# State-space mixing, cross-attention and routed expert feed-forward over 2048 tokens

A Trainium2 kernel in raw Bass, and a series of changes to it. Each change is traced through the code, then its result is given.

The kernel runs four stages in sequence, each with its own block of queues for sync, gpsimd, scalar, vector and tensor: `before_attention`, `attention`, `route_and_share` and `experts`. The first stage scans the input, normalises 16 tiles and builds keys and values; its function `slots` gives the engines that call it the same order of work, slot by slot. `attention` walks four chunks of 512 queries and four pairs of heads, `route_and_share` transposes the tokens, computes the shared expert and the router and scatters the rows, and `experts` runs the routed products. Many matrix operands are split into a rounded high part and a remainder, both `F32R`, and sums are gathered in PSUM banks that are reused in turn. Semaphores order the engines and the DMA transfers: each producer increments one, and each consumer waits for a count, often worked out from its unit, tile or chunk number.

## The inputs

The reference program's inputs, by name, type and shape:

~~~text
x: float32 [1, 2048, 256]
ctx_1024: float32 [1, 1601, 256]
L0_attn_W_in: float32 [256, 256]
L0_attn_b_in: float32 [256]
L0_attn_log_A: float32 [16, 16]
L0_attn_B_p: float32 [16, 16]
L0_attn_C_p: float32 [16, 16]
L0_attn_W_out: float32 [256, 256]
L0_attn_b_out: float32 [256]
L0_attn_gamma: float32 [256]
L0_attn_beta: float32 [256]
L0_xattn_Wq: float32 [256, 512]
L0_xattn_Wk: float32 [256, 512]
L0_xattn_Wv: float32 [256, 512]
L0_xattn_Wo: float32 [512, 256]
L0_xattn_bo: float32 [256]
L0_ffn_router_w: float32 [16, 256]
L0_ffn_gate_up_proj: float32 [16, 256, 512]
L0_ffn_down_proj: float32 [16, 256, 256]
L0_ffn_shared_gate_w: float32 [1024, 256]
L0_ffn_shared_up_w: float32 [1024, 256]
L0_ffn_shared_down_w: float32 [256, 1024]
~~~

## The kernel

This version passes the check below. Parts that the changes do not touch are left out, as marked.

~~~python
from contextlib import ExitStack
import concourse.bass as bass
from concourse import mybir
F32 = mybir.dt.float32
F32R = mybir.dt.float32r
I32 = mybir.dt.int32
ALU = mybir.AluOpType
ACT = mybir.ActivationFunctionType
AX = mybir.AxisListType
P = 128
S, D = 2048, 256
TILES = S // P
DK = D // P
KEYS = 1601
KEYS_PAD = 1602
KT = (KEYS + P - 1) // P
LAST = KEYS - (KT - 1) * P
HEADS, DH = 8, 64
HID = HEADS * DH
PAIRS = HEADS // 2
QC = 512
CHUNKS = S // QC
QT = QC // P
EPS = 1e-5
TILE_U = 2 * QT
KC = [(0, 402), (402, 400), (802, 400), (1202, 400)]
def before_attention(nc, io, mem):
    K1, K2, V, ident = mem["K1"], mem["K2"], mem["V"], mem["ident"]
    with ExitStack() as ctx:
        def sb(name, shape, dt=F32):
            return ctx.enter_context(nc.sbuf_tensor(name, shape, dt))
        def sem(name):
            return ctx.enter_context(nc.semaphore(name))
# ... lines 34 to 55 left out
        banks = [ctx.enter_context(nc.psum_tensor(f"bank_a{i}", [P, 512], F32)) for i in range(8)]
        d_x = [sem(f"d_xT{c}") for c in range(4)]
        d_win, d_rows = sem("d_win"), sem("d_rows")
        d_ident = sem("d_ident")
        d_ctx, d_wv = sem("d_ctx"), sem("d_wv")
        d_xring = [sem(f"d_xring{i}") for i in range(2)]
        d_dup, d_dup0 = sem("d_dup"), sem("d_dup0")
        d_x1 = sem("d_x1")
        d_x1T = [sem(f"d_x1T{i}") for i in range(2)]
        prep = sem("prep")
        a_exp = sem("a_exp")
        p_in, a_u, v_scan = sem("p_in"), sem("a_u"), sem("v_scan")
        p_out, v_z = sem("p_out"), sem("v_z")
        v_link = sem("v_link")
        v_mv1, v_mv2 = sem("v_mv1"), sem("v_mv2")
# ... lines 71 to 76 left out
        v_shift2, a_x1 = sem("v_shift2"), sem("a_x1")
        p_q0, a_q0, v_q0 = sem("p_q0"), sem("a_q0"), sem("v_q0")
        p_mx0, v_mx0, v_nm0 = sem("p_mx0"), sem("v_mx0"), sem("v_nm0")
        G = TILES // 4
        kunits = [(p, j) for p in range(PAIRS) for j in range(len(KC))]
        kv = ([("k", n) for n in range(4)] + [("v", n) for n in range(8)] + [("k", n) for n in range(4, 8)]
              + [u for n in range(4) for u in (("k", 8 + 2 * n), ("k", 9 + 2 * n), ("v", 8 + n))]
              + [("v", n) for n in range(12, KT)])
        PIECES = TILE_U * len(KC)
        THREE_FROM = 22
        def slots(out=None, key=None, val=None, norm_b=None, shifts=None, norm_c=None, tr=None, query=None, piece=None,
                  low=None):
            def do(f, n, end):
                if f and 0 <= n < end:
                    f(n)
            pieces = iter(range(PIECES))
            for t in range(len(kv) + 4):
                do(out, t, TILES)
                do(norm_b, t - 5, TILES)
                if t % 4 == 1:
                    do(shifts, (t - 9) // 4, G)
                do(norm_c, t - 10, TILES)
                do(tr, t - 12, TILES)
                if t == 16:
                    do(query, 0, 1)
                if t > 16:
                    do(piece, next(pieces, -1), PIECES)
                if t < len(kv):
                    kind, u = kv[t]
                    do(key if kind == "k" else val, u, 16)
                if t > 16:
                    do(piece, next(pieces, -1), PIECES)
                if t < len(kv) and kv[t][0] == "k":
                    do(low, kv[t][1], 16)
                if t >= THREE_FROM:
                    do(piece, next(pieces, -1), PIECES)
        block = ctx.enter_context(nc.Block())
        @block.sync
        def _(sp):
            sp.dma_start(w_in[:], io["w_inT"].rearrange("(k p) n -> p k n", p=P)).then_inc(d_win, 16)
            sp.dma_start(cols[:], io["cols"]).then_inc(d_win, 16)
            for c in range(4):
# ... lines 119 to 130 left out
            load_x(1)
            sp.dma_start(ident[:], io["ident"]).then_inc(d_ident, 16)
            sp.dma_start(wq0[:], io["wq"].rearrange("(k p) n -> p k n", p=P)[:, :, 0:P]).then_inc(d_ident, 16)
            def repeat_keys(p):
                sp.wait_ge(a_khi, 2 * len(KC) * (p + 1))
                for h in (2 * p, 2 * p + 1):
                    sp.dma_start(K1[DH:P, h, :].bitcast(F32), K1[0:DH, h, :].bitcast(F32)
                                 ).then_inc(d_dup if p else d_dup0, 16)
            def store_x1b(g):
                sp.wait_ge(g_x1b, g + 1)
                sp.dma_start(io["x1b"].rearrange("(t p) n -> p t n", p=P)[:, 4 * g:4 * g + 4, :],
                             z[:, 4 * g:4 * g + 4, :]).then_inc(d_x1, 16)
            repeat_keys(0)
            for g in (2, 3):
                sp.wait_ge(v_b, 4 * (g - 1))
                load_x(g)
            store_x1b(0)
            repeat_keys(1)
            for g in range(1, G):
                store_x1b(g)
            repeat_keys(2)
            repeat_keys(3)
            sp.wait_ge(d_x1, 16 * G)
            sp.wait_ge(d_dup, 16 * (HEADS - 2))
        @block.gpsimd
        def _(pool):
            pool.memset(mhalf[:], -0.5).then_inc(g_const, 1)
            pool.wait_ge(g_const, 1)
            pool.memset(K2[DH:DH + 1, :, :].bitcast(F32), 1.0).then_inc(g_const, 1)
            pool.wait_ge(g_const, 2)
# ... lines 161 to 190 left out
        def _(act):
# ... lines 192 to 210 left out
            def transposed(t):
# ... lines 212 to 216 left out
                if t >= QT + 2:
                    act.wait_ge(d_x1T[t % 2], 16 * ((t - QT) // 2))
                act.activation(x1Tb[:, t % 2], banks[t % 2][:, 0:D].rearrange("p (k n) -> p k n", k=DK),
                               ACT.Copy).then_inc(a_t, 1)
                act.wait_ge(a_t, t + 1)
                act.dma_start(io["x1T"].rearrange("(k p) n -> p k n", p=P)[:, :, t * P:(t + 1) * P],
                              x1Tb[:, t % 2]).then_inc(d_x1T[t % 2], 16)
            def norm_c(t):
                if t % 4 == 0:
                    act.wait_ge(v_shift2, t // 4 + 1)
                act.activation(z[:, t], z[:, t], ACT.Identity, bias=shift[:, t:t + 1], scale=rstd[:, 1, t:t + 1]
                               ).then_inc(a_x1, 1)
            def query_high(_):
                act.wait_ge(p_q0, 1)
                for h in range(2):
                    act.activation(Q1[0:DH, h], banks[2][DH * h:DH * h + DH, :], ACT.Copy).then_inc(a_q0, 1)
            slots(key=key_high, val=value, norm_c=norm_c, tr=transposed, query=query_high)
            act.wait_ge(d_x1T[0], 16 * (TILES - QT) // 2)
            act.wait_ge(d_x1T[1], 16 * (TILES - QT) // 2)
        @block.vector
        def _(dve):
            links = [0]
            def link(ins):
                links[0] += 1
                ins.then_inc(v_link, 1)
# ... lines 242 to 252 left out
            for n in range(8):
# ... lines 254 to 258 left out
                dve.tensor_tensor_scan(u, decay[:, 2, e:e + 1].to_broadcast([P, 512]), u,
                                       state[:, e, c * 512 - 1:c * 512] if c else 0.0,
                                       ALU.mult, ALU.add).then_inc(v_scan, 1)
            def key_low(n):
                p, j = kunits[n]
                k0, kn = KC[j]
                dve.wait_ge(a_khi, 2 * (n + 1))
                for h in range(2):
                    dve.tensor_tensor(K2[0:DH, 2 * p + h, k0:k0 + kn], banks[4 + n % 2][DH * h:DH * h + DH, 0:kn],
                                      K1[0:DH, 2 * p + h, k0:k0 + kn].bitcast(F32), ALU.subtract).then_inc(v_klo, 1)
            def norm_a(t):
                if t == 0:
                    dve.wait_ge(d_rows, 80)
# ... lines 272 to 275 left out
                dve.bn_aggr(mv[:, 0, t], stats[:, t % 4, 0, :]).then_inc(v_mv1, 1)
            def norm_b(t):
                if t % 4 == 0:
                    dve.wait_ge(g_rstd1, t // 4 + 1)
# ... lines 280 to 285 left out
                dve.bn_aggr(mv[:, 1, t], stats[:, t % 4, 1, :]).then_inc(v_mv2, 1)
            def shifts(g):
                dve.wait_ge(g_rstd2, g + 1)
                tiles = slice(4 * g, 4 * g + 4)
                dve.scalar_tensor_tensor(shift[:, tiles], mv[:, 1, tiles, 0], -1.0, rstd[:, 1, tiles], ALU.mult, ALU.mult
                                         ).then_inc(v_shift2, 1)
            def query_low(_):
                for h in range(2):
                    dve.wait_ge(a_q0, h + 1)
                    dve.tensor_tensor(Q1[DH:P, h], banks[2][DH * h:DH * h + DH, :], Q1[0:DH, h].bitcast(F32), ALU.subtract
                                      ).then_inc(v_q0, 1)
            def piece_maximum(n):
                dve.wait_ge(p_mx0, n + 1)
                u, j = n // len(KC), n % len(KC)
                dve.tensor_reduce(mxp[:, 0, u, j:j + 1], banks[2 + (n + 1) % 2][:, 0:KC[j][1]], AX.X, ALU.max
                                  ).then_inc(v_mx0, 1)
            slots(out=norm_a, low=key_low, norm_b=norm_b, shifts=shifts, query=query_low, piece=piece_maximum)
            dve.wait_ge(v_mx0, PIECES)
            dve.tensor_reduce(nm[:, 0], mxp[:, 0], AX.X, ALU.max, negate=True).then_inc(v_nm0, 1)
            dve.wait_ge(v_nm0, 1)
        @block.tensor
        def _(pe):
            for n in range(8):
# ... lines 309 to 320 left out
            def out_proj(t):
# ... lines 322 to 327 left out
                mm.then_inc(p_out, 1)
            def key(n):
                p, j = kunits[n]
                k0, kn = KC[j]
# ... lines 332 to 349 left out
            def transpose(t):
# ... lines 351 to 357 left out
                mm.then_inc(p_t, 1)
            def query(_):
                pe.wait_ge(a_t, QT)
                pe.wait_ge(v_z, TILES)
                for k in range(DK):
                    mm = pe.matmul(banks[2][:], wq0[:, k, :], x1T[:, k, :], start=(k == 0), stop=(k == DK - 1))
                mm.then_inc(p_q0, 1)
            def piece(n):
                u, j = n // len(KC), n % len(KC)
                h, i = u // QT, u % QT
                k0, kn = KC[j]
                if n == 0:
                    pe.wait_ge(v_q0, 2)
                    pe.wait_ge(d_dup0, 32)
                if n >= 2:
                    pe.wait_ge(v_mx0, n - 1)
# ... lines 374 to 376 left out
STEP_MX = 1 + 2 * QT * len(KC)
CHUNK_MISC = 2 * PAIRS + 2
G_ADDS = KT - 1
DIVS = 8
LAST_V = (3, 5, 7, 9, 11, 12)
SEED = 1
DIVIDE_AFTER = (2, 4, 6, 9, 12, 15, 18, 21)
OUTPUT_AT = (9, 11)
RESIDUAL_AFTER = [3 * (t - 1) for t in OUTPUT_AT]
RING = 4
def attention(nc, io, mem):
    K1, K2, V, ident = mem["K1"], mem["K2"], mem["V"], mem["ident"]
    x1T, mxp, nm = mem["x1T"], mem["mxp"], mem["nm"]
    with ExitStack() as ctx:
        def sb(name, shape, dt=F32):
            return ctx.enter_context(nc.sbuf_tensor(name, shape, dt))
        def sem(name):
            return ctx.enter_context(nc.semaphore(name))
# ... lines 395 to 413 left out
        st = [ctx.enter_context(nc.psum_tensor(f"st{i}", [P, 2 * QC], F32)) for i in range(2)]
        av = ctx.enter_context(nc.psum_tensor("av", [P, QC], F32))
        misc = ctx.enter_context(nc.psum_tensor("misc", [P, QC], F32))
        mx = [ctx.enter_context(nc.psum_tensor(f"mx{i}", [P, QC], F32)) for i in range(2)]
# ... lines 418 to 441 left out
        LAST_SUM_USE = CHUNKS * CHUNK_MISC
        def parity(p):
            return (p + 1) % 2
        block = ctx.enter_context(nc.Block())
        @block.sync
        def _(sp):
            def queries(F, par, n):
                sp.wait_ge(a_hi, (F + 1) * 2)
                sp.sem_inc(s_free, 1)
                if n:
                    sp.wait_ge(p_qk, SEED + (F - 1) * KT)
                sp.sem_inc(s_free, 1)
                sp.dma_start(Q2[0:DH, par].bitcast(F32), Q1[par][0:DH].bitcast(F32)).then_inc(d_q2[par], 16)
# ... lines 455 to 460 left out
            def store(c):
                sp.wait_ge(v_x2, (c + 1) * QT)
                sp.sem_inc(s_free, 1)
                sp.dma_start(io["x2"].rearrange("(t p) n -> p t n", p=P)[:, bass.ds(c * QT, QT), :], x1[:]).then_inc(d_x2, 16)
                sp.sem_inc(s_free, 1)
            def chunk(c, first, last):
                for p in range(PAIRS):
                    F = c * PAIRS + (p + 1)
                    maxima(c * PAIRS + p, p % 2)
                    if not (last and p == PAIRS - 1):
                        queries(F, parity(p), True)
                    if p == PAIRS - 2 and not last:
                        sp.wait_ge(p_q, (c + 1) * PAIRS)
                        sp.sem_inc(s_free, 1)
                        sp.sem_inc(s_free, 1)
                        sp.dma_start(x1T[:], io["x1T"].rearrange("(k p) n -> p k n", p=P)[:, :, bass.ds((c + 1) * QC, QC)]
                                     ).then_inc(d_x1Tc, 16)
                    if p == 1 and not first:
                        store(c - 1)
                        sp.wait_ge(d_x2, c * 16)
                        sp.sem_inc(s_free, 1)
                        sp.dma_start(x1[:], io["x1b"].rearrange("(t p) n -> p t n", p=P)[:, bass.ds(c * QT, QT), :]
                                     ).then_inc(d_x1c, 16)
            queries(0, 0, False)
            sp.dma_start(wq[:], io["wq"].rearrange("(k p) n -> p k n", p=P)).then_inc(d_wq, 16)
            sp.dma_start(wo[:], io["wo"].rearrange("(k p) n -> p k n", p=P)).then_inc(d_wo, 16)
            sp.dma_start(x1[:], io["x1b"].rearrange("(t p) n -> p t n", p=P)[:, 0:QT, :]).then_inc(d_x1c, 16)
            chunk(0, True, False)
            with sp.Fori(1, CHUNKS - 1) as c:
                chunk(c, False, False)
            chunk(CHUNKS - 1, False, True)
            sp.wait_ge(p_qk, SEED + (CHUNKS * PAIRS - 1) * KT)
            for c in range(CHUNKS - 1):
                sp.dma_start(mem["x2"][:, c * QT:(c + 1) * QT], io["x2"].rearrange("(t p) n -> p t n", p=P)[:, c * QT:(c + 1) * QT, :]
                             ).then_inc(mem["d_x2i"][c], 16)
            for i, name in enumerate(("s_gateT", "s_upT")):
                sp.dma_start(mem["uncut"][:, i], io[name].rearrange("(k p) n -> p k n", p=P)).then_inc(mem["d_gu"], 16)
        @block.gpsimd
        def _(pool):
            pool.sem_inc(g_add, G_ADDS)
            pool.memset(ones[:], 1.0).then_inc(g_ones, 1)
            pool.wait_ge(g_ones, 1)
            pool.memset(mhalf3[:], -0.5).then_inc(g_ones, 1)
            pool.wait_ge(g_ones, 2)
            pool.memset(eps3[:], EPS).then_inc(g_ones, 1)
            pool.wait_ge(g_ones, 3)
            def inverse(c):
                pool.wait_ge(v_mv3, (c + 1) * QT)
                pool.tensor_tensor(ve3[:], mv3[:, :, 1], eps3[:], ALU.add).then_inc(g_link3, 1)
                pool.wait_ge(g_link3, c + 1)
                pool.tensor_tensor(rstd3[:], ve3[:], mhalf3[:], ALU.pow).then_inc(g_rs3, 1)
                pool.wait_ge(g_rs3, c + 1)
            def chunk(c, first, last):
                for p in range(PAIRS):
                    shared = LAST_V if last and p == PAIRS - 1 else ()
                    for n, t in enumerate(t for t in range(1, KT) if t not in shared):
                        if p == 0 and t == KT - 1 and not first:
                            inverse(c - 1)
                        r = rows_of(t)
                        pool.wait_ge(a_probs, (c * PAIRS + p) * KT + (2 + t + 1))
                        if n == 0:
                            pool.wait_ge(p_sum, SEED + c * PAIRS + p)
                            so_far = probs[:, (p * KT) % RING]
                        else:
                            so_far = accG
                            pool.wait_ge(g_add, (c * PAIRS + p) * G_ADDS + (G_ADDS + n))
                        pool.tensor_tensor(accG[0:r], so_far[0:r], probs[0:r, (p * KT + t) % RING], ALU.add).then_inc(g_add, 1)
            chunk(0, True, False)
            with pool.Fori(1, CHUNKS - 1) as c:
                chunk(c, False, False)
            chunk(CHUNKS - 1, False, True)
        @block.scalar
        def _(act):
# ... lines 534 to 561 left out
            def chunk(c, first, last):
                for p in range(PAIRS):
                    ahead = not (last and p == PAIRS - 1)
                    F = c * PAIRS + (p + 1)
                    if ahead:
                        q_high(F, parity(p), 0, True)
                        q_high(F, parity(p), 1, True)
                    if p > 0:
                        copy_av(c, p - 1)
                    elif not first:
                        copy_av(c - 1, PAIRS - 1)
                    for t in range(KT):
                        exp(c, p, t)
# ... lines 575 to 581 left out
        def _(dve):
# ... lines 583 to 639 left out
            def chunk(c, first, last):
                for p in range(PAIRS):
                    ahead = not (last and p == PAIRS - 1)
                    F = c * PAIRS + (p + 1)
# ... lines 644 to 685 left out
        def _(pe):
# ... lines 687 to 705 left out
            def max_transpose(c, p):
                pe.wait_ge(v_nm, c * PAIRS + (p + 1))
                pe.wait_ge(v_misc, SEED + max_use(c, p))
                pe.transpose(misc[0:2 * QT, 0:P], nm[:, p % 2], ident[:]).then_inc(p_mT, 1)
            def scores_1(c, p, t):
                g, r = p * KT + t, rows_of(t)
# ... lines 712 to 734 left out
            def sums(c, p, use, shared=False):
                S0 = c * PAIRS + p
                parts = [accG]
                if shared:
                    parts.append(accL)
                    pe.wait_ge(v_add, len(LAST_V))
                    pe.wait_ge(g_add, CHUNKS * PAIRS * G_ADDS + G_ADDS - len(LAST_V))
                else:
                    pe.wait_ge(g_add, (S0 + 2) * G_ADDS)
# ... lines 744 to 771 left out
            def chunk(c, first, last):
                for p in range(PAIRS):
# ... lines 774 to 783 left out
                    max_transpose(c, p)
                    scores_1(c, p, 1)
                    if ahead:
                        pe.wait_ge(v_mx, use - 1)
                        if first and p == 0:
                            pe.wait_ge(d_wq, 16)
                        if pair == 0:
                            pe.wait_ge(d_x1Tc, (c + 1) * 16)
                        q_proj(pair, par)
                    if before:
                        values(*before, KT - 1)
                    scores_2(c, p, 0)
                    scores_2(c, p, 1)
# ... lines 797 to 817 left out
EXPERTS, FE = 16, 256
SF = 1024
FK = SF // P
ETILES = TILES + EXPERTS - 1
GRID_REV, GRID_THR, GRID_J, GRID_ID = 0, EXPERTS, EXPERTS + TILES, EXPERTS + TILES + ETILES
GRID = GRID_ID + TILES
ROW = D + 1
ZT = 4
def route_and_share(nc, io, mem):
    x2, pos, te, ident = mem["x2"], mem["pos"], mem["te"], mem["ident"]
    w_gate_up, w_down = mem["w_gate_up"], mem["w_down"]
    with ExitStack() as ctx:
        def sb(name, shape, dt=F32):
            return ctx.enter_context(nc.sbuf_tensor(name, shape, dt))
        def sem(name):
            return ctx.enter_context(nc.semaphore(name))
        wgu = [[sb(f"w{n}_{part}", [P, DK, SF], F32R) for part in ("high", "low")] for n in ("gate", "up")]
        uncut = [mem["uncut"][:, i] for i in range(2)]
        x2s = sb("x2s", [P, TILES // 2, ROW])
# ... lines 837 to 863 left out
        bt = [ctx.enter_context(nc.psum_tensor(f"bt{i}", [P, 512], F32)) for i in range(2)]
        bg = [ctx.enter_context(nc.psum_tensor(f"bg{i}", [P, 512], F32)) for i in range(2)]
        bu = [ctx.enter_context(nc.psum_tensor(f"bu{i}", [P, 512], F32)) for i in range(2)]
        br = ctx.enter_context(nc.psum_tensor("br", [P, 512], F32))
        bp = ctx.enter_context(nc.psum_tensor("bp", [P, 512], F32))
# ... lines 869 to 880 left out
        LOGITS_AT = {0: 0, 2: 1, 4: 2, 6: 3}
        lgT = work[0:EXPERTS, :, :, :].rearrange("p a t n -> p (a t n)")
        def bank_of(t):
            return (bt[0], bt[1], br, bp)[t] if t < QT else bt[t % 2]
        def tiles_at(f):
# ... lines 886 to 888 left out
        def _(sp):
            sp.dma_start(wr[:], io["routerT"].rearrange("(k p) n -> p k n", p=P)).then_inc(d_r, 16)
            sp.dma_start(grid[:], io["grid"]).then_inc(d_r, 16)
            sp.dma_start(upper[:], io["upper"]).then_inc(d_r, 16)
            sp.dma_start(wd[:], io["s_downT"].rearrange("(k p) n -> p k n", p=P)).then_inc(d_wd, 16)
            sp.wait_ge(g_zero, 1)
            for t in range(0, ETILES, ZT):
                n = min(ZT, ETILES - t)
                sp.dma_start(io["sorted_x"].rearrange("(t p) n -> p t n", p=P)[:, t:t + n, :],
                             zero[:].unsqueeze(1).to_broadcast([P, n, ROW])
                             ).then_inc(d_zero, 16)
            def load_gate_up(e):
                sp.dma_start(w_gate_up[:, e * DK:(e + 4) * DK, :],
                             io["gate_up"].rearrange("e (k p) n -> p (e k) n", p=P)[:, e * DK:(e + 4) * DK, :]
                             ).then_inc(mem["d_experts"], 16)
            for e in range(4, EXPERTS, 4):
                load_gate_up(e)
            down_rows = io["down"].rearrange("e (k p) n -> p (e k) n", p=P)
            sp.dma_start(w_down[:, 0:EXPERTS, :], down_rows[:, 0:EXPERTS, :]).then_inc(mem["d_experts"], 16)
            sp.wait_ge(v_wlo, 2 * FK)
            load_gate_up(0)
            sp.wait_ge(d_zero, 16 * ((ETILES + ZT - 1) // ZT))
            sp.wait_ge(d_scatter, 16 * TILES)
            sp.wait_ge(p_gu, CHUNKS * FK)
            for r in range(UNROLL):
                sp.dma_start(mem["xs"][:, r], io["sorted_x"].rearrange("(t p) n -> p t n", p=P)[:, r, :]
                             ).then_inc(mem["d_xs"][r], 16)
            sp.dma_start(w_down[:, EXPERTS:2 * EXPERTS, :], down_rows[:, EXPERTS:2 * EXPERTS, :]
                         ).then_inc(mem["d_experts"], 16)
        @block.gpsimd
        def _(pool):
# ... lines 920 to 926 left out
            pool.tensor_tensor(rsl[:, 1], rsl[:, 0], constl[:, 1], ALU.pow).then_inc(g_rsl, 1)
            pool.memset(zero[:], 0.0).then_inc(g_zero, 1)
            pool.wait_ge(g_zero, 1)
            pool.memset(allone[:], 1.0).then_inc(g_zero, 1)
            pool.wait_ge(g_zero, 2)
            pool.memset(onesr[:], 1.0).then_inc(g_zero, 1)
            pool.wait_ge(g_zero, 3)
            pool.memset(carry[:, 0, :], 0.0).then_inc(g_zero, 1)
            pool.wait_ge(g_zero, 4)
            pool.wait_ge(v_score, 2)
            pool.wait_ge(v_last, QT)
            for half in range(2):
# ... lines 939 to 943 left out
                for n, t in enumerate(tiles):
                    pool.tensor_scalar(x2s[:, n, 0:D], x2[:, t], esc[:, 2, t:t + 1], 0.0, ALU.mult, ALU.add
                                       ).then_inc(g_x2s, 1)
                pool.tensor_copy(x2s[:, :, D], grid[:, GRID_ID + tiles[0]:GRID_ID + tiles[-1] + 1]).then_inc(g_zero, 1)
                if not half:
                    pool.wait_ge(v_pos, 1)
                    pool.wait_ge(d_zero, 16 * ((ETILES + ZT - 1) // ZT))
                pool.wait_ge(g_zero, 4 + half + 1)
                for n, t in enumerate(tiles):
                    pool.wait_ge(g_x2s, t + 1)
# ... lines 954 to 956 left out
        def _(act):
            def cut_high(f):
                act.wait_ge(d_gu, 32)
                for n in range(2):
                    act.activation(wgu[n][0][:, :, f * P:(f + 1) * P], uncut[n][:, :, f * P:(f + 1) * P], ACT.Copy
                                   ).then_inc(a_whi, 1)
            def copy_transposed(tiles):
                for t in tiles:
                    act.wait_ge(p_tr, t + 1)
                    act.activation(x2T[0][:, :, t * P:(t + 1) * P], bank_of(t)[:, 0:D].rearrange("p (k n) -> p k n", k=DK),
                                   ACT.Copy).then_inc(a_tr, 1)
            def gates(c):
                for f in range(FK):
                    if isinstance(c, int):
                        copy_transposed(tiles_at(f)[:1])
                    act.wait_ge(p_gu, c * FK + (f + 1))
                    act.activation(hT[:, f], bg[f % 2][:], ACT.Silu).then_inc(a_silu, 1)
                    if isinstance(c, int) and f + 2 < FK:
                        cut_high(f + 2)
                    if isinstance(c, int):
                        copy_transposed(tiles_at(f)[1:])
                    if isinstance(c, int) and f in LOGITS_AT:
                        act.wait_ge(p_lgT, 2 * LOGITS_AT[f] + 1)
                        act.activation(lgT, br[0:EXPERTS, :], ACT.Copy).then_inc(a_lgT, 1)
            cut_high(0)
            copy_transposed(range(QT))
            cut_high(1)
            act.wait_ge(d_r, 48)
            act.activation(wr_parts[0][:], wr[:], ACT.Copy).then_inc(a_wr, 1)
            gates(0)
            act.wait_ge(v_route, 2)
            act.activation(esc[:, 0], top[:], ACT.Exp, scale=-1.0).then_inc(a_sc, 1)
            with act.Fori(1, CHUNKS) as c:
                gates(c)
        @block.vector
        def _(dve):
# ... lines 993 to 1015 left out
            def count():
                dve.wait_ge(p_px, 1)
                dve.wait_ge(g_zero, 4)
                for t in range(TILES):
                    step(dve.tensor_tensor(carry[:, t + 1], bp[:, 256 + t * EXPERTS:256 + (t + 1) * EXPERTS], carry[:, t],
# ... lines 1021 to 1044 left out
            def residual(c, tiles=range(QT)):
                dve.wait_ge(g_x2s, TILES // 2 if isinstance(c, int) else TILES)
                for i in tiles:
                    dve.wait_ge(p_dn, c * QT + (i + 1))
                    t = c * QT + i
                    xx = x2[:, t] if isinstance(t, int) else x2[:, bass.ds(t, 1), :].squeeze(1)
                    dve.tensor_tensor(xx, bt[i % 2][:, 0:D], xx, ALU.add).then_inc(v_base, 1)
            def x_low(tiles):
                for t in tiles:
                    dve.wait_ge(a_tr, t + 1)
                    tile = slice(t * P, (t + 1) * P)
                    dve.tensor_tensor(x2T[1][:, :, tile], bank_of(t)[:, 0:D].rearrange("p (k n) -> p k n", k=DK),
                                      x2T[0][:, :, tile].bitcast(F32), ALU.subtract).then_inc(v_xlo, 1)
            def w_low(f):
                for n in range(2):
                    cols = slice(f * P, (f + 1) * P)
                    dve.wait_ge(a_whi, 2 * f + n + 1)
                    dve.tensor_tensor(wgu[n][1][:, :, cols], uncut[n][:, :, cols], wgu[n][0][:, :, cols].bitcast(F32),
                                      ALU.subtract).then_inc(v_wlo, 1)
            w_low(0)
            x_low(range(QT))
            w_low(1)
            for i in range(QT):
                dve.bn_stats(stl[:, i], mem["x1"][:, i]).then_inc(v_mvl, 1)
            for i in range(QT):
                dve.wait_ge(v_mvl, i + 1)
                dve.bn_aggr(mvl[:, i], stl[:, i]).then_inc(v_mvl, 1)
            dve.wait_ge(g_rsl, 1)
            for i in range(QT):
                dve.tensor_scalar(x2[:, TILES - QT + i], mem["x1"][:, i], mvl[:, i, 0:1], rsl[:, 1, i:i + 1],
                                  ALU.subtract, ALU.mult).then_inc(v_last, 1)
            dve.wait_ge(a_wr, 1)
            dve.tensor_tensor(wr_parts[1][:], wr[:], wr_parts[0][:].bitcast(F32), ALU.subtract).then_inc(v_wr, 1)
            for f in range(FK):
                x_low(tiles_at(f)[:1])
                hidden(0, f)
                x_low(tiles_at(f)[1:])
                if f + 2 < FK:
                    w_low(f + 2)
            choose()
            residual(0, (0, 1))
# ... lines 1086 to 1094 left out
        def _(pe):
            def logits(c):
# ... lines 1097 to 1099 left out
                for k in range(DK):
                    for n, (xp, wp) in enumerate(((0, 0), (1, 0), (0, 1))):
                        mm = pe.matmul(br[0:EXPERTS, :], wr_parts[wp][:, k, :], x2T[xp][:, k, c * 512:(c + 1) * 512],
                                       start=(k == n == 0), stop=(k == DK - 1 and n == 2))
                mm.then_inc(p_lgT, 1)
            def logits_by_token(c):
                pe.wait_ge(a_lgT, c + 1)
                for i in range(QT):
                    t = c * QT + i
                    mm = pe.transpose(bp[:, t * EXPERTS:(t + 1) * EXPERTS], lgT[:, i * P:(i + 1) * P],
                                      ident[0:EXPERTS, 0:EXPERTS])
                mm.then_inc(p_lgT, 1)
            def transposes(tiles):
                for t in tiles:
                    if t >= TILES - QT:
                        pe.wait_ge(v_last, t - (TILES - QT) + 1)
                    elif t % QT == 0:
                        pe.wait_ge(d_x2i[t // QT], 16)
                    if t >= QT:
                        pe.wait_ge(v_xlo, t - 1)
                    for k in range(DK):
                        mm = pe.transpose(bank_of(t)[:, k * P:(k + 1) * P], x2[:, t, k * P:(k + 1) * P], ident[:])
                    mm.then_inc(p_tr, 1)
            def gate_up(c, f):
                cols = slice(c * 512, (c + 1) * 512) if isinstance(c, int) else bass.ds(c * 512, 512)
                if f >= 2 or not isinstance(c, int):
                    pe.wait_ge(v_h, c * FK + max(f - 1, 0))
                if isinstance(c, int):
                    pe.wait_ge(v_wlo, 2 * (f + 1))
                for w, bank in zip(wgu, (bg, bu)):
                    products = [(w[0], x2T[0]), (w[1], x2T[0]), (w[0], x2T[1])]
                    for k in range(DK):
                        for n, (wp, xp) in enumerate(products):
                            mm = pe.matmul(bank[f % 2][:], wp[:, k, f * P:(f + 1) * P], xp[:, k, cols],
                                           start=(k == n == 0), stop=(k == DK - 1 and n == len(products) - 1))
                    if bank is bg and isinstance(c, int):
                        transposes(tiles_at(f)[:1])
                mm.then_inc(p_gu, 1)
            def down(c, tiles=range(QT)):
                if 0 in tiles:
                    pe.wait_ge(v_h, c * FK + (FK - 1))
                for i in tiles:
                    if i >= 2 or not isinstance(c, int):
                        pe.wait_ge(v_base, c * QT + max(i - 1, 0))
                    for f in range(FK):
                        if i == 0 and f == FK - 1:
                            pe.wait_ge(v_h, c * FK + FK)
                        mm = pe.matmul(bt[i % 2][:, 0:D], hT[:, f, i * P:(i + 1) * P], wd[:, f, :],
                                       start=(f == 0), stop=(f == FK - 1))
                    mm.then_inc(p_dn, 1)
            transposes(range(QT))
            pe.wait_ge(v_xlo, QT)
            for f in range(FK):
                gate_up(0, f)
                transposes(tiles_at(f)[1:])
                if f == 0:
                    pe.wait_ge(d_r, 48)
                    pe.wait_ge(v_wr, 1)
                if f in LOGITS_AT:
# ... lines 1159 to 1163 left out
            pe.wait_ge(v_oh, 1)
            pe.wait_ge(g_zero, 2)
            pe.matmul(bp[:, 0:256], upper[:], oneh[:].rearrange("p t n -> p (t n)"), start=True, stop=True)
            pe.matmul(bp[:, 256:512], allone[:], oneh[:].rearrange("p t n -> p (t n)"), start=True, stop=True
# ... lines 1168 to 1173 left out
UNROLL = 6
TURNS = (ETILES - 1) // UNROLL
def experts(nc, io, mem):
    base, pos, te, ident = mem["x2"], mem["pos"], mem["te"], mem["ident"]
    w_gate_up, w_down = mem["w_gate_up"], mem["w_down"]
    with ExitStack() as ctx:
        def sb(name, shape, dt=F32):
            return ctx.enter_context(nc.sbuf_tensor(name, shape, dt))
        def sem(name):
            return ctx.enter_context(nc.semaphore(name))
# ... lines 1184 to 1199 left out
        bx = [ctx.enter_context(nc.psum_tensor(f"bx{i}", [P, 512], F32)) for i in range(2)]
        bgu = [ctx.enter_context(nc.psum_tensor(f"bgu{i}", [P, 512], F32)) for i in range(2)]
        bh = [ctx.enter_context(nc.psum_tensor(f"bh{i}", [P, 512], F32)) for i in range(2)]
        by = [ctx.enter_context(nc.psum_tensor(f"by{i}", [P, 512], F32)) for i in range(2)]
# ... lines 1204 to 1215 left out
        def _(sp):
            xs_rows = io["sorted_x"].rearrange("(t p) n -> p t n", p=P)
            def load(j, r):
                sp.dma_start(xs[:, r], xs_rows[:, bass.ds(j, 1), :].squeeze(1)).then_inc(d_xs[r], 16)
            with sp.Fori(0, TURNS - 1) as i:
                for r in range(UNROLL):
                    sp.wait_ge(p_x, i * UNROLL + (r + 1))
                    sp.wait_ge(v_row, i * UNROLL + (r + 1))
                    sp.sem_inc(s_turn, 1)
                    load(i * UNROLL + (r + UNROLL), r)
            for j in range(TURNS * UNROLL, ETILES):
                sp.wait_ge(p_x, j - UNROLL + 1)
                sp.wait_ge(v_row, j - UNROLL + 1)
                load(j, j % UNROLL)
            for r in range(UNROLL):
                sp.wait_ge(d_y[r], 16 * ((ETILES - 1 - r) // UNROLL + 1))
            for g in range(TILES // 4):
                sp.dma_start(yg[:, 4 * g:4 * g + 4, :],
                             io["routed"][1:S + 1, :].rearrange("(t p) n -> p t n", p=P)[:, 4 * g:4 * g + 4, :]
                             ).then_inc(d_yg[g], 16)
            out_rows = io["out"].rearrange("(t p) n -> p t n", p=P)
            for t in range(0, TILES, 2):
                sp.wait_ge(a_out, t + 2)
                sp.dma_start(out_rows[:, t:t + 2, :], base[:, t:t + 2, :]).then_inc(d_out, 16)
            sp.wait_ge(d_out, 16 * TILES // 2)
        @block.gpsimd
        def _(pool):
            pool.memset(mhalf4[:], -0.5).then_inc(g_c4, 1)
            pool.wait_ge(g_c4, 1)
            pool.memset(eps4[:], EPS).then_inc(g_c4, 1)
            pool.wait_ge(g_c4, 2)
            def store(j, r, turn):
                pool.wait_ge(v_y, j + 1)
                pool.sem_inc(g_c4, 1)
                if r or turn is not None:
                    before = (r - 1) % UNROLL
                    pool.wait_ge(d_y[before], 16 * ((0 if turn is None else turn) + (1 if r else 0)))
                    pool.sem_inc(g_c4, 1)
                pool.indirect_dma_start(io["routed"][:, :], bass.IndirectOffsetOnAxis(row[:, r:r + 1], 0),
                                        ysb[:, r, :], None).then_inc(d_y[r], 16)
            for r in range(UNROLL):
                store(r, r, None)
            with pool.Fori(1, TURNS) as i:
                for r in range(UNROLL):
                    store(i * UNROLL + r, r, i)
            for j in range(TURNS * UNROLL, ETILES):
                store(j, j % UNROLL, j // UNROLL)
            def inverse(g):
                pool.wait_ge(v_mv4, 4 * (g + 1))
                pool.tensor_tensor(ve4[:, 4 * g:4 * g + 4], mv4[:, 4 * g:4 * g + 4, 1], eps4[:], ALU.add).then_inc(g_l4, 1)
                pool.wait_ge(g_l4, g + 1)
                pool.tensor_tensor(rstd4[:, 4 * g:4 * g + 4], ve4[:, 4 * g:4 * g + 4], mhalf4[:], ALU.pow).then_inc(g_r4, 1)
            for g in range(4):
                inverse(g)
        @block.scalar
        def _(act):
            def copy_x(j, r):
                act.wait_ge(p_x, j + 1)
                act.activation(xsT[:, r], bx[r % 2][:, 0:D], ACT.Copy).then_inc(a_x, 1)
            def gate(j, r):
                act.wait_ge(p_e, j + 1)
                act.activation(sil[:, r], bgu[r % 2][:, 0:FE], ACT.Silu).then_inc(a_s, 1)
            copy_x(0, 0)
            copy_x(1, 1)
            gate(0, 0)
            with act.Fori(0, TURNS - 1) as i:
                for n in range(UNROLL):
                    copy_x(i * UNROLL + (n + 2), (2 + n) % UNROLL)
                    gate(i * UNROLL + (n + 1), (1 + n) % UNROLL)
            for j in range((TURNS - 1) * UNROLL + 1, ETILES):
                if j + 1 < ETILES:
                    copy_x(j + 1, (j + 1) % UNROLL)
                gate(j, j % UNROLL)
            for t in range(TILES):
                if t % 4 == 0:
                    act.wait_ge(v_shift, t // 4 + 1)
                act.activation(base[:, t], base[:, t], ACT.Identity, bias=shift4[:, t:t + 1], scale=rstd4[:, t:t + 1]
                               ).then_inc(a_out, 1)
# ... lines 1294 to 1340 left out
        def _(pe):
# ... lines 1342 to 1356 left out
            def transpose_h(j, r):
# ... lines 1358 to 1360 left out
                for k in range(DK):
                    mm = pe.transpose(bh[r % 2][:, k * P:(k + 1) * P], h[:, r, k * P:(k + 1) * P], ident[:])
                mm.then_inc(p_h, 1)
            def down(j, r):
# ... lines 1365 to 1393 left out
def program(nc, io, stages=3):
    with ExitStack() as outer:
        def sb(name, shape, dt=F32):
            return outer.enter_context(nc.sbuf_tensor(name, shape, dt))
        def next_address():
            return (nc.sbuf_base + 31) // 32 * 32
        mem = {"ident": sb("ident", [P, P]),
               "x1": sb("x1", [P, QT, D])}
        start = next_address()
        mem["x2"] = nc.alloc_sbuf_tensor_at("x2", [P, TILES, D], F32, offset=start)
        mem["uncut"] = nc.alloc_sbuf_tensor_at("uncut", [P, 2, DK, SF], F32, offset=start + 4 * TILES * D)
        mem["d_x2i"] = [outer.enter_context(nc.semaphore(f"d_x2i{c}")) for c in range(CHUNKS - 1)]
        mem["d_gu"] = outer.enter_context(nc.semaphore("d_gu"))
        mem["d_xs"] = [outer.enter_context(nc.semaphore(f"d_xs{i}")) for i in range(UNROLL)]
        mem["d_experts"] = outer.enter_context(nc.semaphore("d_experts"))
        with ExitStack() as ctx:
            for name, shape, dt in (("K1", [P, HEADS, KEYS_PAD], F32R), ("K2", [P, HEADS, KEYS_PAD], F32R),
                                    ("V", [P, KT, HID], F32),
                                    ("x1T", [P, DK, QC], F32),
                                    ("mxp", [P, 2, TILE_U, len(KC)], F32),
                                    ("nm", [P, 2, TILE_U], F32)):
                mem[name] = ctx.enter_context(nc.sbuf_tensor(name, shape, dt))
            mem["Q1"] = [ctx.enter_context(nc.sbuf_tensor("Q1a", [P, 2, QC], F32R))]
# ... lines 1417 to 1430 left out
_SCRATCH = {"x1b": (S, D), "x1T": (D, S), "x2": (S, D), "sorted_x": (ETILES * P, ROW), "routed": (S + 1, D)}
def kernel(x, ctx_1024, L0_attn_W_in, L0_attn_b_in, L0_attn_log_A, L0_attn_B_p, L0_attn_C_p, L0_attn_W_out,
# ... lines 1433 to 1439 left out
    host = {
# ... lines 1441 to 1444 left out
        "b_out": L0_attn_b_out, "gamma": L0_attn_gamma, "beta": L0_attn_beta, "bo": L0_xattn_bo,
        "wq": L0_xattn_Wq, "wk": L0_xattn_Wk, "wv": L0_xattn_Wv, "wo": L0_xattn_Wo,
        "routerT": L0_ffn_router_w.T, "gate_up": L0_ffn_gate_up_proj, "down": L0_ffn_down_proj,
        "s_gateT": L0_ffn_shared_gate_w.T, "s_upT": L0_ffn_shared_up_w.T, "s_downT": L0_ffn_shared_down_w.T,
        "ident": np.eye(P, dtype=np.float32), "upper": np.triu(np.ones((P, P), np.float32), 1),
        "grid": np.concatenate([np.tile(np.concatenate([EXPERTS - np.arange(EXPERTS), P * np.arange(TILES), np.arange(ETILES)]
                                       ).astype(np.float32), (P, 1)),
# ... lines 1452 to 1455 left out
    for name, a in host.items():
        a = np.ascontiguousarray(a)
        arrays["in_" + name] = a
        io[name] = nc.dram_tensor("in_" + name, a.shape, mybir.dt.from_np(a.dtype), kind="ExternalInput").ap()
    for name, shape in _SCRATCH.items():
        io[name] = nc.dram_tensor("scratch_" + name, shape, F32, kind="Internal").ap()
    io["out"] = nc.dram_tensor("out_0", (S, D), F32, kind="ExternalOutput").ap()
# ... lines 1463 to 1466 left out
~~~

## The check

Each version is built for the chip and then run in the instruction-level simulator with its race detector on. The run must end, and the outputs must be finite and agree with the reference within bounds. A version can fail by a data race (a PSUM bank conflict among them), a semaphore race, a deadlock, NaN or inf, wrong values, a read of memory that it has not written, or a refusal by the build. The simulator fills memory that was never written with NaN and refuses most reads of bytes that still belong to an earlier tile.

## Change 1, to the kernel above

~~~diff
--- before.py
+++ after.py
@@ -59,7 +59,8 @@
         d_ident = sem("d_ident")
         d_ctx, d_wv = sem("d_ctx"), sem("d_wv")
         d_xring = [sem(f"d_xring{i}") for i in range(2)]
-        d_dup, d_dup0 = sem("d_dup"), sem("d_dup0")
+        d_dup0 = sem("d_dup0")
+        d_dup = mem["d_dup"]
         d_x1 = sem("d_x1")
         d_x1T = [sem(f"d_x1T{i}") for i in range(2)]
         prep = sem("prep")
@@ -146,12 +147,12 @@
                 load_x(g)
             store_x1b(0)
             repeat_keys(1)
-            for g in range(1, G):
-                store_x1b(g)
+            store_x1b(1)
             repeat_keys(2)
+            store_x1b(2)
+            store_x1b(3)
             repeat_keys(3)
             sp.wait_ge(d_x1, 16 * G)
-            sp.wait_ge(d_dup, 16 * (HEADS - 2))
         @block.gpsimd
         def _(pool):
             pool.memset(mhalf[:], -0.5).then_inc(g_const, 1)
@@ -787,6 +788,7 @@
                         pe.wait_ge(v_mx, use - 1)
                         if first and p == 0:
                             pe.wait_ge(d_wq, 16)
+                            pe.wait_ge(mem["d_dup"], (HEADS - 2) * 16)
                         if pair == 0:
                             pe.wait_ge(d_x1Tc, (c + 1) * 16)
                         q_proj(pair, par)
@@ -1402,6 +1404,7 @@
         start = next_address()
         mem["x2"] = nc.alloc_sbuf_tensor_at("x2", [P, TILES, D], F32, offset=start)
         mem["uncut"] = nc.alloc_sbuf_tensor_at("uncut", [P, 2, DK, SF], F32, offset=start + 4 * TILES * D)
+        mem["d_dup"] = outer.enter_context(nc.semaphore("d_dup"))
         mem["d_x2i"] = [outer.enter_context(nc.semaphore(f"d_x2i{c}")) for c in range(CHUNKS - 1)]
         mem["d_gu"] = outer.enter_context(nc.semaphore("d_gu"))
         mem["d_xs"] = [outer.enter_context(nc.semaphore(f"d_xs{i}")) for i in range(UNROLL)]
~~~

The change moves `d_dup` to the outer scope, interleaves the later `store_x1b` and `repeat_keys` calls, and replaces the sync queue's closing wait on `d_dup` with a tensor wait before the first `q_proj` in `attention`. Two things are to be checked: whether every read of `K1[DH:P]` for heads 2 to 7 follows that wait, and whether the new sync order lets each `a_khi` and `g_x1b` wait be met.

`repeat_keys` writes `K1[DH:P, h, :]` with two transfers per pair, 16 each. Pair 0 counts on `d_dup0`; heads 2 to 7 bring `d_dup` to 96, which is `(HEADS - 2) * 16`. `piece` takes `h = u // QT` with `u` below 8, so the first stage multiplies with heads 0 and 1 only, behind `pe.wait_ge(d_dup0, 32)`. In `attention`, products with heads 2 to 7 need the queries of pairs 1 to 3, which `q_proj` makes, and its first call stands behind the new wait in tensor's queue. `K1` is an entry of `mem`, so a repeat still in flight between the stages lands in its own tensor.

Sync now waits for `g_x1b` at 2, `a_khi` at 24, `g_x1b` at 3 and 4, then `a_khi` at 32. Sixteen key units at 2 each give 32, and four groups give 4. The loads by `load_x` and the `d_dup0` repeats still come earlier. The reordered transfers raise only `d_x1`, which sync itself awaits, and `d_dup`, awaited in the next stage. No engine of this stage depends on their order, so each wait is met.

Verdict: it passes the check.

Result: the version passed the check.

## Change 2, on top of change 1

~~~diff
--- before.py
+++ after.py
@@ -81,10 +81,9 @@
         G = TILES // 4
         kunits = [(p, j) for p in range(PAIRS) for j in range(len(KC))]
         kv = ([("k", n) for n in range(4)] + [("v", n) for n in range(8)] + [("k", n) for n in range(4, 8)]
-              + [u for n in range(4) for u in (("k", 8 + 2 * n), ("k", 9 + 2 * n), ("v", 8 + n))]
-              + [("v", n) for n in range(12, KT)])
+              + [u for n in range(8, KT) for u in (("k", n), ("v", n))] + [("k", n) for n in range(KT, 16)])
         PIECES = TILE_U * len(KC)
-        THREE_FROM = 22
+        THREE_FROM = 24
         def slots(out=None, key=None, val=None, norm_b=None, shifts=None, norm_c=None, tr=None, query=None, piece=None,
                   low=None):
             def do(f, n, end):
@@ -300,7 +299,7 @@
                 u, j = n // len(KC), n % len(KC)
                 dve.tensor_reduce(mxp[:, 0, u, j:j + 1], banks[2 + (n + 1) % 2][:, 0:KC[j][1]], AX.X, ALU.max
                                   ).then_inc(v_mx0, 1)
-            slots(out=norm_a, low=key_low, norm_b=norm_b, shifts=shifts, query=query_low, piece=piece_maximum)
+            slots(out=norm_a, key=key_low, norm_b=norm_b, shifts=shifts, query=query_low, piece=piece_maximum)
             dve.wait_ge(v_mx0, PIECES)
             dve.tensor_reduce(nm[:, 0], mxp[:, 0], AX.X, ALU.max, negate=True).then_inc(v_nm0, 1)
             dve.wait_ge(v_nm0, 1)
~~~

The change alternates keys and values in `kv` from unit 8 and puts keys 13 to 15 last, sets `THREE_FROM` to 24, and calls `key_low` from the key slot. Two things are to be checked: whether `key_low` ahead of the second `piece_maximum` closes no cycle of waits with `piece` and `key`, and whether the bank waits of `key` and `value` hold in the new `kv` order.

`slots` gives every engine that calls it one order: piece, key or value, piece, low, third piece. For unit `n` tensor issues `key(n)`, scalar raises `a_khi`, and vector's `key_low(n)` waits for `2 * (n + 1)`. All three now share the key place. The second `piece_maximum` is held behind `key_low(n)`, but tensor issues `key(n)` before that piece, so `key_low` needs nothing that lies behind it. `piece(n)` waits for `v_mx0` at `n - 1`, reductions of pieces two or more back. Each of these waits points backward in the order. Slots 17 to 23 issue 14 pieces and slots 24 to 29 the other 18, which makes 32.

`do(key if kind == "k" else val, u, 16)` passes only the unit number. Keys still ascend from 0 to 15 and values from 0 to 12, in one list for tensor and scalar. Key `n` uses `banks[4 + n % 2]`; its predecessor there is still unit `n - 2`, whose `key_low` sits in an earlier slot. Query and pieces keep banks 2 and 3, and `transposed` keeps 0 and 1. The moved values all stand after slot 15, the last slot with `out`.

Verdict: it passes the check.

Result: the version passed the check.

## Change 3, to the kernel above

~~~diff
--- before.py
+++ after.py
@@ -80,8 +80,7 @@
         G = TILES // 4
         kunits = [(p, j) for p in range(PAIRS) for j in range(len(KC))]
         kv = ([("k", n) for n in range(4)] + [("v", n) for n in range(8)] + [("k", n) for n in range(4, 8)]
-              + [u for n in range(4) for u in (("k", 8 + 2 * n), ("k", 9 + 2 * n), ("v", 8 + n))]
-              + [("v", n) for n in range(12, KT)])
+              + [u for n in range(8, KT) for u in (("k", n), ("v", n))] + [("k", n) for n in range(KT, 16)])
         PIECES = TILE_U * len(KC)
         THREE_FROM = 22
         def slots(out=None, key=None, val=None, norm_b=None, shifts=None, norm_c=None, tr=None, query=None, piece=None,
@@ -963,7 +962,7 @@
             def copy_transposed(tiles):
                 for t in tiles:
                     act.wait_ge(p_tr, t + 1)
-                    act.activation(x2T[0][:, :, t * P:(t + 1) * P], bank_of(t)[:, 0:D].rearrange("p (k n) -> p k n", k=DK),
+                    act.activation(x2T[0][:, :, t * P:(t + 1) * P], bt[t % 2][:, 0:D].rearrange("p (k n) -> p k n", k=DK),
                                    ACT.Copy).then_inc(a_tr, 1)
             def gates(c):
                 for f in range(FK):
@@ -978,8 +977,8 @@
                     if isinstance(c, int) and f in LOGITS_AT:
                         act.wait_ge(p_lgT, 2 * LOGITS_AT[f] + 1)
                         act.activation(lgT, br[0:EXPERTS, :], ACT.Copy).then_inc(a_lgT, 1)
+            copy_transposed(range(QT))
             cut_high(0)
-            copy_transposed(range(QT))
             cut_high(1)
             act.wait_ge(d_r, 48)
             act.activation(wr_parts[0][:], wr[:], ACT.Copy).then_inc(a_wr, 1)
~~~

The change reorders `kv` from unit 8, makes `copy_transposed` read `bt[t % 2]`, and runs it before `cut_high(0)`. Two things are to be checked: whether `x2T[0]` and `x2T[1]` together carry each tile of `x2` while `transposes` and `x_low` use `bank_of(t)`, and whether the bank waits of `key` and `value` hold in the new `kv` order.

`transposes` puts tiles 0 to 3 into `bt[0]`, `bt[1]`, `br` and `bp`; from tile 4 on `bank_of(t)` is `bt[t % 2]`. Only tiles 2 and 3 change: there `x2T[0]` receives the rounded tile 0 or 1. `x_low` takes the true tile from `bank_of(t)` and subtracts whatever `x2T[0]` holds, so, up to rounding, the two parts still add up to tile `t`. The product that `products` and `logits` omit becomes a weight remainder times a full-size difference, still of rounding size.

By the Trainium skill's page "PSUM — Partial Sum Buffer", two engines reading one bank collide. Vector starts with `w_low(0)`, which waits for `a_whi` at 2, and `cut_high(0)` now follows all four copies on scalar's in-order queue. `x_low(0)` therefore starts after them. Tiles 4 and 5 wait for `v_xlo` at 3 and 4 before rewriting `bt`.

`do` hands `key` and `val` only a unit number. Keys still ascend from 0 to 15 and values from 0 to 12, and key `n` still follows `n - 2` in `banks[4 + n % 2]`, with that unit's `key_low` in an earlier slot.

Verdict: it passes the check.

Result: the version passed the check.

## Change 4, to the kernel above

~~~diff
--- before.py
+++ after.py
@@ -1115,10 +1115,10 @@
                         pe.wait_ge(v_last, t - (TILES - QT) + 1)
                     elif t % QT == 0:
                         pe.wait_ge(d_x2i[t // QT], 16)
-                    if t >= QT:
+                    if t >= 2:
                         pe.wait_ge(v_xlo, t - 1)
                     for k in range(DK):
-                        mm = pe.transpose(bank_of(t)[:, k * P:(k + 1) * P], x2[:, t, k * P:(k + 1) * P], ident[:])
+                        mm = pe.transpose(bt[t % 2][:, k * P:(k + 1) * P], x2[:, t, k * P:(k + 1) * P], ident[:])
                     mm.then_inc(p_tr, 1)
             def gate_up(c, f):
                 cols = slice(c * 512, (c + 1) * 512) if isinstance(c, int) else bass.ds(c * 512, 512)
@@ -1149,6 +1149,7 @@
                     mm.then_inc(p_dn, 1)
             transposes(range(QT))
             pe.wait_ge(v_xlo, QT)
+            pe.wait_ge(g_zero, 2)
             for f in range(FK):
                 gate_up(0, f)
                 transposes(tiles_at(f)[1:])
~~~

The change makes `transposes` write `bt[t % 2]`, waits on `v_xlo` from tile 2 on, and adds a tensor wait for `g_zero` at 2 before the `gate_up` loop. Two things are to be checked: whether `g_zero` reaches 2 without work that tensor issues after that wait, and whether `copy_transposed` and `x_low` read, through `bank_of(t)`, the bank that `transposes` wrote for each tile.

On gpsimd `g_zero` is raised by `pool.memset(zero[:], 0.0)` and then by `pool.memset(allone[:], 1.0)`, both behind the work on `rsl`. Vector's work ahead of its own wait on `g_rsl` is `w_low(0)`, four `x_low` tiles, `w_low(1)` and the statistics of `mem["x1"]`. That needs `p_tr` for tiles 0 to 3, which tensor issues before the new wait. The count of 2 does not hang on later tensor work.

`transposes` now writes tile 2 into `bt[0]`, after `v_xlo` at 1. The reader is unchanged: for tile 2 scalar waits for `p_tr` at 3 and copies `bank_of(t)`, and `(bt[0], bt[1], br, bp)[2]` is `br`. In this stage `br` is written by `logits`, which tensor reaches only after `pe.wait_ge(v_xlo, QT)` and the first `gate_up`.

By order of allocation `br` is the seventh bank, which `attention` held as `mx[0]`. The copy of tile 2 thus reads bytes that still belong to an earlier tensor. Tile 3 and `bp` have the same fault, and `x_low(2)` would read `br` too, but both come after this copy. A chip would take what `attention` left there for the tokens.

Verdict: it reads memory that it has not written, or goes out of bounds.

Result: the version read memory that it had not written, or went out of bounds.

~~~text
RuntimeError: Attempt to read data for psum tensor br (id: 21) accessed memory that's potentially conflicting with
  - mx0 (line 417, 
~~~

## Change 5, on top of change 2

~~~diff
--- before.py
+++ after.py
@@ -299,7 +299,7 @@
                 u, j = n // len(KC), n % len(KC)
                 dve.tensor_reduce(mxp[:, 0, u, j:j + 1], banks[2 + (n + 1) % 2][:, 0:KC[j][1]], AX.X, ALU.max
                                   ).then_inc(v_mx0, 1)
-            slots(out=norm_a, key=key_low, norm_b=norm_b, shifts=shifts, query=query_low, piece=piece_maximum)
+            slots(out=norm_a, low=key_low, norm_b=norm_b, shifts=shifts, query=query_low, piece=piece_maximum)
             dve.wait_ge(v_mx0, PIECES)
             dve.tensor_reduce(nm[:, 0], mxp[:, 0], AX.X, ALU.max, negate=True).then_inc(v_nm0, 1)
             dve.wait_ge(v_nm0, 1)
@@ -481,8 +481,8 @@
                         sp.sem_inc(s_free, 1)
                         sp.dma_start(x1[:], io["x1b"].rearrange("(t p) n -> p t n", p=P)[:, bass.ds(c * QT, QT), :]
                                      ).then_inc(d_x1c, 16)
+            sp.dma_start(wq[:], io["wq"].rearrange("(k p) n -> p k n", p=P)).then_inc(d_wq, 16)
             queries(0, 0, False)
-            sp.dma_start(wq[:], io["wq"].rearrange("(k p) n -> p k n", p=P)).then_inc(d_wq, 16)
             sp.dma_start(wo[:], io["wo"].rearrange("(k p) n -> p k n", p=P)).then_inc(d_wo, 16)
             sp.dma_start(x1[:], io["x1b"].rearrange("(t p) n -> p t n", p=P)[:, 0:QT, :]).then_inc(d_x1c, 16)
             chunk(0, True, False)
~~~

The change returns `key_low` to the low slot, after the second `piece_maximum`, and issues the load of `wq` before `queries(0, 0, False)`. Two things are to be checked: whether the space of `wq` is free of earlier accesses when its load starts without the `a_hi` wait, and whether the `v_klo` and `v_mx0` counts that tensor waits for are reached with `key_low` in that slot.

The load of `wq` now precedes `sp.wait_ge(a_hi, (F + 1) * 2)` inside `queries`. The engines' own instructions of `before_attention` end with its block, the same border that lets `route_and_share` open with the load of `wr` and no wait. What could outlast it is a transfer. The stores of `z` are closed by `sp.wait_ge(d_x1, 16 * G)`, at 64, and those of `x1Tb` by scalar's two waits at 96. Loads are awaited by the engines of that stage that use them. That leaves the repeats under `d_dup`, which may still run, and both their ends lie in `K1`, which `mem` keeps through `attention`. So `wq` takes free bytes, and tensor reads it after `d_wq` at 16.

In a key slot from 24 on vector now reduces two pieces, runs `key_low(n)`, then reduces a third; tensor issues piece, `key(n)`, piece, piece. Unit `n` shares `banks[4 + n % 2]` with unit `n - 2`, whose `key_low` lies in an earlier slot and needs no work that tensor issues later. The third piece needs the slot's first reduced, ahead of `key_low`. The list calls all 16 units, so `v_klo` gets 32 increments and `v_mx0` gets 32.

Verdict: it passes the check.

Result: the version passed the check.

## Change 6, on top of change 2

~~~diff
--- before.py
+++ after.py
@@ -83,7 +83,7 @@
         kv = ([("k", n) for n in range(4)] + [("v", n) for n in range(8)] + [("k", n) for n in range(4, 8)]
               + [u for n in range(8, KT) for u in (("k", n), ("v", n))] + [("k", n) for n in range(KT, 16)])
         PIECES = TILE_U * len(KC)
-        THREE_FROM = 24
+        THREE_FROM = 22
         def slots(out=None, key=None, val=None, norm_b=None, shifts=None, norm_c=None, tr=None, query=None, piece=None,
                   low=None):
             def do(f, n, end):
~~~

The change lowers `THREE_FROM` from 24 to 22, so that slots issue a third piece two steps earlier. Two things are to be checked: whether each piece is still issued once and in one order on tensor and vector, with matching `p_mx0` and `v_mx0` counts, and whether `key_low` in the key slot closes no cycle of waits with `key` and the three pieces.

Each call of `slots` makes its own `iter(range(PIECES))`, and `next(pieces, -1)` is evaluated whether or not the engine passes `piece`. Tensor and vector therefore draw equal numbers at equal places. Slots 17 to 21 issue 10 pieces, slots 22 to 28 issue 21, and slot 29 the last one, 32 in all; `do` rejects the later -1. `piece_maximum(n)` waits for `p_mx0` at `n + 1` and raises `v_mx0` once, so `dve.wait_ge(v_mx0, PIECES)` is met. Pieces alternate between `banks[3]` and `banks[2]`, and `piece(n)` waits for `v_mx0` at `n - 1`, which covers piece `n - 2` in its bank.

Keys 11 to 15 share slots 22, 24, 26, 27 and 28 with three pieces. With `m` the slot's first piece, vector runs maximum `m`, `key_low`, maxima `m + 1` and `m + 2`; tensor runs piece `m`, `key`, pieces `m + 1` and `m + 2`. Piece `m + 2` needs the maxima up to `m`, ahead of `key_low`. `key_low` needs `a_khi` from a key issued before piece `m + 1`. Piece `m + 3` needs maximum `m + 1`, behind a `key_low` whose key is already issued. No wait points forward, so no circle closes.

Verdict: it passes the check.

Result: the version passed the check.

## Change 7, on top of change 3

~~~diff
--- before.py
+++ after.py
@@ -104,11 +104,7 @@
                     kind, u = kv[t]
                     do(key if kind == "k" else val, u, 16)
                 if t > 16:
-                    do(piece, next(pieces, -1), PIECES)
-                if t < len(kv) and kv[t][0] == "k":
-                    do(low, kv[t][1], 16)
-                if t >= THREE_FROM:
-                    do(piece, next(pieces, -1), PIECES)
+                    do(piece, 2 * (t - 17) + 1, PIECES)
         block = ctx.enter_context(nc.Block())
         @block.sync
         def _(sp):
@@ -298,7 +294,7 @@
                 u, j = n // len(KC), n % len(KC)
                 dve.tensor_reduce(mxp[:, 0, u, j:j + 1], banks[2 + (n + 1) % 2][:, 0:KC[j][1]], AX.X, ALU.max
                                   ).then_inc(v_mx0, 1)
-            slots(out=norm_a, low=key_low, norm_b=norm_b, shifts=shifts, query=query_low, piece=piece_maximum)
+            slots(out=norm_a, key=key_low, norm_b=norm_b, shifts=shifts, query=query_low, piece=piece_maximum)
             dve.wait_ge(v_mx0, PIECES)
             dve.tensor_reduce(nm[:, 0], mxp[:, 0], AX.X, ALU.max, negate=True).then_inc(v_nm0, 1)
             dve.wait_ge(v_nm0, 1)
@@ -962,7 +958,7 @@
             def copy_transposed(tiles):
                 for t in tiles:
                     act.wait_ge(p_tr, t + 1)
-                    act.activation(x2T[0][:, :, t * P:(t + 1) * P], bt[t % 2][:, 0:D].rearrange("p (k n) -> p k n", k=DK),
+                    act.activation(x2T[0][:, :, t * P:(t + 1) * P], bank_of(t)[:, 0:D].rearrange("p (k n) -> p k n", k=DK),
                                    ACT.Copy).then_inc(a_tr, 1)
             def gates(c):
                 for f in range(FK):
@@ -977,8 +973,8 @@
                     if isinstance(c, int) and f in LOGITS_AT:
                         act.wait_ge(p_lgT, 2 * LOGITS_AT[f] + 1)
                         act.activation(lgT, br[0:EXPERTS, :], ACT.Copy).then_inc(a_lgT, 1)
+            cut_high(0)
             copy_transposed(range(QT))
-            cut_high(0)
             cut_high(1)
             act.wait_ge(d_r, 48)
             act.activation(wr_parts[0][:], wr[:], ACT.Copy).then_inc(a_wr, 1)
~~~

The change removes the low slot and third piece from `slots`, numbers the second piece `2 * (t - 17) + 1`, calls `key_low` from the key slot, and restores `bank_of(t)` and the earlier order around `copy_transposed`. Two things are to be checked: whether `key_low` between the pieces closes no cycle of waits with `key`, and whether the piece calls cover every index below `PIECES` exactly once.

`key=key_low` puts `key_low(n)` at the key place of the slot. Tensor issues `key(n)` there and scalar raises `a_khi` there, both ahead of the second piece, so the wait for `2 * (n + 1)` needs nothing that vector does later. Every key unit is served although the low slot is gone, and no circle forms.

The first piece call draws `next(pieces, -1)`, now once per slot, while the second is `2 * (t - 17) + 1`. Slot 17 issues pieces 0 and 1; slot 18 issues 1 again, then 3. Both products of piece 1 go to `banks[2 + (n + 1) % 2]`, which is `banks[2]`. `if n >= 2` gives piece 1 no wait on `v_mx0`, so tensor rewrites `banks[2]` without regard to vector. Both calls of `piece_maximum(1)` wait for `p_mx0` at 2, which slot 17 supplies; the rewrite is the third increment.

Nothing orders that write and vector's read of the bank, a collision by the Trainium skill's page "PSUM — Partial Sum Buffer". Pieces 16, 18, up to 30 are also never issued, but their columns of `mxp` matter only at the closing reduction.

Verdict: it fails with a data race.

Result: the version failed with a data race.

~~~text
PsumBankConflict: PSUM bank conflict (core 0): DVE READ(bank_a2) and the earlier PE WRITE(bank_a2) both use PSUM bank 2, partitions 0-31, and nothing orders them: the earlier instruction is PE instruction #103 and engine DVE is only synchronized with PE instructions through #100. Two engines may not access one 2048-byte PSUM bank within the same 32-partition quadrant at the same time, reads included and whether or not their bytes overlap (here partitions 0-127 on PE and 0-127 on DVE): the bank is one single-ported RAM per partition and the hardware does not arbitrate. On trn2 the NEFF runs to completion and NRT reports TRAINIUM_NC_ERROR_TYPE_PSUM_COLLISION (NRT_EXEC_COMPLETED_WITH_ERR, code 1004), a colliding read can return corrupted data and a colliding Activation or DVE write is mostly dropped; measured for every pairing of a PE write, an Activation read or write and a DVE read or write in one block, clean across quadrants and across banks. Order the two with a semaphore wait, or put them on different banks. (neuron-cc's scheduler fences such pairs, in a pass concourse does not run; Tile serializes the accesses to each PSUM bank.)
[cut]
~~~
